# A change to a kernel

A Trainium2 kernel in raw Bass. Each change is traced through the code before it is run; then its result is given, and at the end why.

## The inputs

From the reference program:

~~~python
kernel_name = 'mk_macaron_d1_jaxref_r4_aebc8a'
_drawn_inputs = setup_inputs
def setup_inputs(seed: int=0):
    np.random.seed(seed)
    _w = jnp.asarray
    def _L0_attn_setup():
        import jax, jax.numpy as jnp
        import numpy as np
        NUM_HEADS = 16
        LN_EPS = 1e-05
        FEAT_EPS = 0.0001
        key = jax.random.key(seed)
        ks = jax.random.split(key, 4)
        B, L, D = (2, 512, 256)
        scale = 0.02
        return {'x': jax.random.normal(ks[0], (B, L, D), dtype=jnp.float32), 'Wqkv': jax.random.normal(ks[1], (3 * D, D), dtype=jnp.float32) * scale, 'bqkv': jnp.zeros((3 * D,), dtype=jnp.float32), 'Wout': jax.random.normal(ks[2], (D, D), dtype=jnp.float32) * scale, 'bout': jnp.zeros((D,), dtype=jnp.float32), 'gamma': jnp.ones((D,), dtype=jnp.float32), 'beta': jnp.zeros((D,), dtype=jnp.float32)}
    _L0_attn_in = _L0_attn_setup()
    def _L0_ffn_setup():
        import jax, jax.numpy as jnp
        import numpy as np
        BLOCK = 16
        _GRID = jnp.array([0.0, 0.5, 1.0, 1.5, 2.0, 3.0, 4.0, 6.0], dtype=jnp.float32)
        _MID = jnp.array([0.25, 0.75, 1.25, 1.75, 2.5, 3.5, 5.0], dtype=jnp.float32)
        def fp4_quant_dequant(x):
            shape = x.shape
            xb = x.reshape(shape[:-1] + (shape[-1] // BLOCK, BLOCK))
            scale = jnp.max(jnp.abs(xb), axis=-1, keepdims=True) / 6.0
            scale = jnp.maximum(scale, jnp.float32(1e-12))
            xn = xb / scale
            idx = jnp.searchsorted(_MID, jnp.abs(xn))
            q = _GRID[idx] * jnp.sign(xn) * scale
            return q.reshape(shape)
        def fp4_linear(x, w):
            xq = fp4_quant_dequant(x)
            wq = fp4_quant_dequant(w)
            return jnp.einsum('bsk,nk->bsn', xq, wq)
        key = jax.random.key(seed)
        k1, k2, k3, k4 = jax.random.split(key, 4)
        H, I = (256, 704)
        x = jax.random.normal(k1, (4, 1024, H), dtype=jnp.float32)
        w_gate = jax.random.normal(k2, (I, H), dtype=jnp.float32) * 0.02
        w_up = jax.random.normal(k3, (I, H), dtype=jnp.float32) * 0.02
        w_down = jax.random.normal(k4, (H, I), dtype=jnp.float32) * 0.02
        return {'x': x, 'w_gate': w_gate, 'w_up': w_up, 'w_down': w_down}
    _L0_ffn_in = _L0_ffn_setup()
    _d = {'L0_attn_x': _L0_attn_in['x'], 'L0_attn_Wqkv': _L0_attn_in['Wqkv'], 'L0_attn_bqkv': _L0_attn_in['bqkv'], 'L0_attn_Wout': _L0_attn_in['Wout'], 'L0_attn_bout': _L0_attn_in['bout'], 'L0_attn_gamma': _L0_attn_in['gamma'], 'L0_attn_beta': _L0_attn_in['beta'], 'L0_ffn_w_gate': _L0_ffn_in['w_gate'], 'L0_ffn_w_up': _L0_ffn_in['w_up'], 'L0_ffn_w_down': _L0_ffn_in['w_down']}
    _x0 = _d['L0_attn_x']
    _d['L0_attn_x'] = jax.random.normal(jax.random.fold_in(jax.random.key(seed), 1), (16, 1024, 256), dtype=_x0.dtype)
    del _x0
    return _d
def setup_inputs(seed=0):
    import zlib
    import numpy as np
    out = dict(_drawn_inputs(seed))
    spreads = {'L0_attn_bqkv': (0.0, 0.1),
     'L0_attn_bout': (0.0, 0.1),
     'L0_attn_gamma': (1.0, 0.2),
     'L0_attn_beta': (0.0, 0.1)}
    factors = {'L0_ffn_w_gate': 3.281, 'L0_ffn_w_up': 3.259, 'L0_ffn_w_down': 3.286}
    for name, (base, spread) in spreads.items():
        noise = np.random.default_rng([zlib.crc32(name.encode()), seed]).standard_normal(out[name].shape)
        drawn = base * np.exp(spread * noise) if base else spread * noise
        out[name] = jnp.asarray(drawn.astype(out[name].dtype))
    for name, factor in factors.items():
        out[name] = (out[name] * factor).astype(out[name].dtype)
    return out
~~~

## The kernel

This version passes the check below. Parts that the changes do not touch are left out, as marked.

~~~python
from contextlib import ExitStack
from dataclasses import dataclass
from typing import Callable
import math
import concourse.bass as bass
from concourse import mybir
F32 = mybir.dt.float32
F16 = mybir.dt.float16
BF16 = mybir.dt.bfloat16
I16 = mybir.dt.int16
I32 = mybir.dt.int32
ALU = mybir.AluOpType
ACT = mybir.ActivationFunctionType
AXX = mybir.AxisListType.X
RMAX = bass.bass_isa.ReduceOp.max
P = 128
D = 256
DC = D // P
INNER = 704
SUB = P // 2
BLK = 16
XB = D // BLK
HB = INNER // BLK
HEADS, E = 16, 16
# ... lines 25 to 36 left out
def blocks(ap):
    return ap.rearrange("p (b k) -> p b k", k=BLK)
def over_block(ap, n):
    return ap.unsqueeze(2).to_broadcast([ap.shape[0], n, BLK])
def column(ap, t):
    return ap[:, bass.ds(t, 1)]
def valid(t, n):
# ... lines 44 to 56 stand in the diff
    def loop_end(n_ahead, begin, turn):
        return begin + (N - n_ahead - begin) // turn * turn
# ... lines 59 to 72 stand in the diff
def macaron(nc, x, wqkv, bqkv, wout, bout, gamma, beta, wg, wu, wd, out):
    B, L, _ = x.shape
    N = B * L // P
    CH = L // P
    x_t = x.rearrange("b (c p) d -> (b c) p d", p=P)
    out_t = out.rearrange("b (c p) d -> (b c) p d", p=P)
    with ExitStack() as whole:
# ... lines 80 to 88 left out
        unscale = sbuf("unscale", [P, 4])
# ... lines 90 to 95 left out
        A = attention_constants(sbuf, N)
        area = (nc.sbuf_base + 31) // 32 * 32
        sbuf("stage_area", [P, (nc.sbuf_usable_end - nc.sbuf_base) // 4 - 16])
        def at(name, offset, shape, dt=F32):
            return nc.alloc_sbuf_tensor_at(name, shape, dt, offset=area + offset)
# ... lines 101 to 112 left out
        def _(sp):
# ... lines 114 to 122 left out
            in_order(sp, ffn_step, -5, -4)
            of_attn.load_v(sp, 4, 8)
            in_order(sp, ffn_step, -4, -3)
            of_attn.load_rows(sp)
            in_order(sp, ffn_step, -3, 1)
            in_order(sp, ffn_step, 1, 2)
            of_ffn.turn_hi(sp)
            of_ffn.turn_lo(sp)
# ... lines 131 to 137 stand in the diff
            sp.wait_ge(stored, 16 * N)
        @block.vector
        def _(dve):
            ffn_step = of_ffn_0.vector
# ... lines 142 to 159 left out
            of_attn.powers(dve)
            of_ffn.values(dve, 2)
            in_order(dve, ffn_step, 0, 1)
            of_ffn.lower(dve, 2)
# ... lines 164 to 170 stand in the diff
            ffn_step = of_ffn_0.gpsimd
            of_ffn.gpsimd(pool)
            of_attn.gpsimd(pool)
            in_order(pool, ffn_step, -6, -4)
            of_ffn.quotients(pool, 0)
            of_ffn.quotients(pool, 1)
            in_order(pool, ffn_step, -4, -1)
# ... lines 178 to 265 left out
def prepare_ffn(nc, sem, scratch, wg, wu, wd, wgu_hi, wgu_lo, wd_hi, wd_lo, unscale, ident, ident16, minus_half, eps, minus_one, offsets):
    COLS = DC * INNER
    NB = COLS // BLK
# ... lines 269 to 271 left out
    with ExitStack() as scope:
        names = ("gate", "up", "down")
        taken = 0
        def sb(shape, dt=F32):
            nonlocal taken
            cols = math.prod(shape[1:]) * (1 if dt == F32 else 0.5)
            first, taken = taken, taken + -(-int(cols) // 8) * 8
# ... lines 279 to 281 left out
        scale, inv = [[sb([P, NB]) for _ in names] for _ in range(2)]
        quarter = [sb([P, COLS], I16) for _ in names]
# ... lines 284 to 293 left out
        ps = scope.enter_context(nc.psum_tensor("ps_prep", [P, 5, 1024], F16))
# ... lines 295 to 297 left out
        step, top_ready, top_turned = sem("prep_step"), sem("prep_top"), sem("prep_top_turned")
# ... lines 299 to 354 left out
        def powers(dve, first, end):
            at = slice(first, end)
# ... lines 357 to 386 left out
        for n, dst in ((0, wgu_hi), (1, wgu_lo)):
            for w in GATE_UP:
                for a, b in ((0, RT // 2 + 1), (RT // 2 + 1, RT)):
                    src = [(hi, lo)[n][w][:, t * P:(t + 1) * P] for t in range(a, b)]
                    at = slice(w * INNER + a * SUB, w * INNER + b * SUB)
# ... lines 392 to 400 left out
        def tensor_gate_up(pe):
            for s, (w, n, src, _) in enumerate(sets):
# ... lines 403 to 410 left out
                for j, a in enumerate(src):
                    last = nc.tensor.transpose(ps[:, s % 3, j * P:(j + 1) * P], a, ident16[:])
                last.then_inc(set_turned, 1)
            drained(pe)
        def turn_hi(sp):
            sp.wait_ge(hi_ready, DOWN + 1)
            for t in range(DC):
                at = slice(t * P, (t + 1) * P)
# ... lines 419 to 452 left out
X_AHEAD = 4
W = INNER + D
def ffn_places(**first):
    places, at = {}, 45696
# ... lines 457 to 467 left out
def ffn(nc, S, T, at, N, half, x_sb, x_t, out_t, wgu_hi, wgu_lo, wd_hi, wd_lo, unscale, minus_half, eps, minus_one, offsets,
        x_loaded, attn_added, stored):
    base, round_base = half * N, half * (N + X_AHEAD)
    with ExitStack() as scope:
# ... lines 472 to 474 left out
        def pair(name, shape, dt=F32):
            return [at(f"ffn{half}_{name}{j}", place[name][j], shape, dt) for j in range(2)]
# ... lines 477 to 483 left out
        scale = pair("scale", [P, W // BLK])
        y = sb("y", [P, W])
        quarter = sb("quarter", [P, W], I16)
# ... lines 487 to 506 left out
        def ready(eng, name, t, k=1, per=1):
            eng.wait_ge(S[name], (t + base) * per + k)
        def freed(eng, name, t, bufs, per=1):
            before = t + base - bufs + 1
            if not (isinstance(before, int) and before <= 0):
                eng.wait_ge(S[name], before * per)
# ... lines 513 to 519 left out
        def round_freed(eng, name, r, bufs):
            before = r + X_AHEAD + round_base - bufs + 1
            if not (isinstance(before, int) and before <= 0):
                eng.wait_ge(S[name], before)
        def in_round(r):
            if not valid(r, N) and not valid(r + X_AHEAD, N):
                return None
            return slice(0 if valid(r, N) else INNER, W if valid(r + X_AHEAD, N) else INNER)
        def blocks_in(cols):
            return slice(cols.start // BLK, cols.stop // BLK)
        def load(sp, t):
            if not (isinstance(t, int) and t == 0):
# ... lines 532 to 538 stand in the diff
                load(sp, tl)
            if valid(tx, N):
                ready(sp, "x_split", tx)
                sp.sem_inc(S["turn"], 1)
                freed(sp, "up_done", tx, 2)
                sp.sem_inc(S["turn"], 1)
                sp.dma_start_transpose(xT[par][:], x_hl[par][:]).then_inc(S["xT" + even_odd], 16)
            if valid(th, N):
                ready(sp, "h_split", th)
                sp.sem_inc(S["turn"], 1)
                freed(sp, "down_done", th, 2)
                sp.sem_inc(S["turn"], 1)
                sp.dma_start_transpose(hT[par][:], h_hl[par][:]).then_inc(S["hT" + even_odd], 16)
            if half == 1 and valid(to, N):
# ... lines 553 to 559 stand in the diff
            if valid(th, N):
                ready(dve, "up_done", th)
                ready(dve, "silu", th)
                nc.vector.scalar_tensor_tensor(hx[par][:, 0:INNER], ps_gu[par][:, INNER:2 * INNER], unscale[:, 1:2], silu[:], ALU.mult, ALU.mult).then_inc(S["h"], 1)
            if front:
# ... lines 565 to 568 left out
                nc.vector.tensor_reduce(amax[:, blocks_in(front)], blocks(hx[par][:, front]), AXX, ALU.max, apply_absolute_value=True).then_inc(S["amax"], 1)
            if front:
# ... lines 571 to 573 left out
                at = blocks_in(front)
                nc.vector.tensor_scalar(scale[par][:, at], amax[:, at], 1.0 / (6.0 * HALF_MIN), MIN_SCALE / HALF_MIN, ALU.mult, ALU.max).then_inc(S["scale"], 1)
# ... lines 576 to 587 left out
            if back:
# ... lines 589 to 593 left out
                nc.vector.tensor_scalar(q[oth][:, back].bitcast(I16), odd[:, back].bitcast(I16), TO_CODE, TO_CODE, ALU.add, ALU.subtract).then_inc(S["q"], 1)
            if front:
                round_ready(dve, "inv", i)
                round_freed(dve, "quarter", i, 1)
                nc.vector.tensor_tensor(blocks(y[:, front]), blocks(hx[par][:, front]), over_block(inv[:, at], at.stop - at.start), ALU.mult).then_inc(S["y"], 1)
            if valid(tx, N):
                ready(dve, "x_scale_hi", tx)
                nc.vector.tensor_tensor(x_scale_lo[par][:], scale[par][:, HB:], x_scale_hi[par][:], ALU.subtract).then_inc(S["x_scale_lo"], 1)
            if valid(th - 1, N):
                ready(dve, "h_scale_hi", th - 1)
                nc.vector.scalar_tensor_tensor(h_scale_lo[oth][:], scale[oth][:, 0:HB], h_rpow2[oth][:], h_scale_hi[oth][:], ALU.mult, ALU.subtract).then_inc(S["h_scale_lo"], 1)
            if valid(th, N):
                ready(dve, "h_top", th)
                freed(dve, "h_unscale", th, 2)
                nc.vector.tensor_scalar(h_pow2[par][:].bitcast(I32), h_top[:].bitcast(I32), EXP_MASK, None, ALU.bitwise_and).then_inc(S["h_pow2"], 1)
# ... lines 609 to 615 stand in the diff
                ready(pool, "var", ts)
                freed(pool, "xn", ts, 2)
                nc.gpsimd.tensor_tensor(rstd[oth][:], var[oth][:], eps[:], ALU.add).then_inc(S["var_eps"], 1)
                ready(pool, "var_eps", ts)
                nc.gpsimd.tensor_tensor(rstd[oth][:], rstd[oth][:], minus_half[:, 0:1], ALU.pow).then_inc(S["rstd"], 1)
            if valid(ts, N):
                ready(pool, "rstd", ts)
            if valid(tx, N):
                round_ready(pool, "q", i - 2)
                ready(pool, "x_scale_lo", tx)
                turned_before(pool, "xT", tx, par)
                nc.gpsimd.tensor_tensor(blocks(x_hl[par][:, 0:D]), blocks(q[par][:, INNER:]), over_block(x_scale_hi[par][:], XB), ALU.mult)
            if valid(ts, N):
                nc.gpsimd.tensor_scalar(shift[oth][:], neg_mean[oth][:], 16.0, rstd[oth][:], ALU.mult, ALU.mult).then_inc(S["shift"], 1)
            if valid(tx, N):
                nc.gpsimd.tensor_tensor(blocks(x_hl[par][:, D:]), blocks(q[par][:, INNER:]), over_block(x_scale_lo[par][:], XB), ALU.mult).then_inc(S["x_split"], 1)
            if valid(th, N):
                round_ready(pool, "q", i - 2)
                ready(pool, "h_scale_lo", th)
# ... lines 635 to 641 stand in the diff
            if valid(tg, N):
                ready(act, "gate_done", tg)
                freed(act, "h", tg, 1)
                nc.scalar.activation(silu[:], ps_gu[par][:, 0:INNER], ACT.Silu, scale=unscale[:, 0:1]).then_inc(S["silu"], 1)
            if back:
                round_ready(act, "y", i - 1)
                round_freed(act, "odd", i - 1, 1)
                nc.scalar.activation(quarter[:, back], y[:, back], ACT.Identity, bias=offsets[:, 0:1], scale=4.0 / HALF_MIN).then_inc(S["quarter"], 1)
            if valid(tm, N):
                if half == 1 and isinstance(tm, int) and tm == 0:
                    for even_odd in ("_even", "_odd"):
                        act.wait_ge(T["xT" + even_odd], N * 8)
                if half == 0:
                    act.wait_ge(x_loaded, (tm + 1) * 16)
                else:
                    act.wait_ge(attn_added, tm + 1)
                freed(act, "shift", tm, 2)
                nc.scalar.activation(scaled_x[:], x_sb[:, tm, :], ACT.Copy, scale=-1.0 / (16.0 * D), accum_out=neg_mean[par][:]).then_inc(S["neg_mean"], 1)
            if valid(tm, N):
                ready(act, "neg_mean", tm)
                freed(act, "var_eps", tm, 2)
            if valid(ts, N):
                ready(act, "h_rpow2", ts)
                freed(act, "h_split", ts, 2)
                nc.scalar.activation(h_scale_hi[oth][:], scale[oth][:, 0:HB], ACT.Copy, scale=h_rpow2[oth][:]).then_inc(S["h_scale_hi"], 1)
                nc.scalar.activation(column(h_unscale, ts), h_pow2[oth][:], ACT.Copy, scale=unscale[:, 2:3]).then_inc(S["h_unscale"], 1)
            if valid(tm, N):
                nc.scalar.activation(squares[par][:], x_sb[:, tm, :], ACT.Square, bias=neg_mean[par][:], scale=1.0 / 16.0, accum_out=var[par][:]).then_inc(S["var"], 1)
            if valid(tn, N):
                if half == 1 and isinstance(tn, int) and tn < 2:
                    act.wait_ge(T["v_done"], N)
                    act.wait_ge(T["k_odd"], N + tn - 1)
                ready(act, "shift", tn)
                round_freed(act, "y", i + 1, 2)
            if back:
                round_ready(act, "quarter", i - 1)
                round_freed(act, "q", i - 1, 1)
                if half == 1 and isinstance(i, int) and i == 1 - X_AHEAD:
                    act.wait_ge(T["num_done"], N)
# ... lines 681 to 687 stand in the diff
                    pe.wait_ge(T["kv_first"], N)
                    pe.wait_ge(T["o_ready"], N)
                turned(pe, "xT", tg, par)
                freed(pe, "silu", tg, 2)
                freed(pe, "h", tg, 2)
                terms = [(c, wgu_hi, c % DC) for c in range(2 * DC)] + [(c, wgu_lo, c) for c in range(DC)]
                for s, (a, b) in enumerate(GU_SLICES):
                    for n, (c, w, k) in enumerate(terms):
                        last = nc.tensor.matmul(ps_gu[par][:, a:b], xT[par][:, c, :], w[:, k, a:b], start=(n == 0), stop=(n == len(terms) - 1))
                    if s == 1:
                        last.then_inc(S["gate_done"], 1)
                last.then_inc(S["up_done"], 1)
            if valid(td, N):
                if half == 1 and isinstance(td, int) and td == 0:
                    pe.wait_ge(T["z_gamma"], N)
                turned(pe, "hT", td, par)
                freed(pe, "added", td, 1)
                terms = [(c, wd_hi) for c in range(HLC)] + [(c, wd_lo) for c in range(HIC)]
                for n, (c, w) in enumerate(terms):
                    last = nc.tensor.matmul(ps_down[:, 0:D], hT[par][:, c, :], w[:, c, :], start=(n == 0), stop=(n == len(terms) - 1))
# ... lines 708 to 714 stand in the diff
VW = E + 1
QT = 3 * DC
@dataclass
class Constants:
    w_hi: object
    w_lo: object
    unscale: object
# ... lines 722 to 736 left out
def attention_constants(sbuf, N):
    def sb(name, shape, dt=F32):
        return sbuf("attn_" + name, shape, dt)
    return Constants(sb("w_hi", [P, QT + DC, DC, P], F16), sb("w_lo", [P, QT + DC, DC, P], F16), sb("unscale", [P, 2]), sb("o_scale", [P, 3]), sb("one", [P, 1]),
                     sb("rows", [P, 3, D]), sb("causal", [P, SUB]), sb("diag", [P, DC, 2 * PAIRS]), sb("even", [P, 1]), sb("odd", [P, 1]),
# ... lines 742 to 748 stand in the diff
def attention(nc, S, at, N, x_sb, A, ident, minus_half, eps, F, attn_added, set_up):
    unscale, o_scale, one, rows, causal, diag, even, odd, of_pair, of_pair_eps, eps2, own, ones3, bout3, feat_eps, keep = (
        A.unscale, A.o_scale, A.one, A.rows, A.causal, A.diag, A.even, A.odd, A.of_pair, A.of_pair_eps, A.eps2, A.own, A.ones3, A.bout3, A.feat_eps, A.keep)
    with ExitStack() as scope:
        def sb(name, shape, dt=F32):
            return at("attn_" + name, ATTN_PLACES[name], shape, dt)
        def pair(name, shape, dt=F32):
            return [at(f"attn_{name}{j}", ATTN_PLACES[name][j], shape, dt) for j in range(2)]
# ... lines 757 to 760 left out
        rstd = pair("rstd", [P, 2])
        shift = pair("shift", [P, 1])
        xn = sb("xn", [P, D])
        x_hl = pair("x_hl", [P, 2 * D], F16)
        xT = pair("xT", [P, 2 * DC, P], F16)
        expo = pair("expo", [P, 2 * DC, P])
        q_feat = pair("q_feat", [P, DC, P])
# ... lines 768 to 775 stand in the diff
        before = pair("before", [P, DC, PAIRS, VW])
        den, rden = sb("den", [P, HEADS]), sb("rden", [P, HEADS])
        o = sb("o", [P, D])
        o_hl = pair("o_hl", [P, 2 * D], F16)
        oT = pair("oT", [P, 2 * DC, P], F16)
# ... lines 781 to 784 left out
        ps_sc = psum("ps_sc", [P, 2, DC, 2, 2, SUB])
# ... lines 786 to 788 left out
        def ready(eng, name, t, k=1, per=1):
            eng.wait_ge(S[name], t * per + k)
        def freed(eng, name, t, bufs, per=1):
            before = t - bufs + 1
            if not (isinstance(before, int) and before <= 0):
                eng.wait_ge(S[name], before * per)
        def last_turned(eng, name):
# ... lines 796 to 803 stand in the diff
        def half_state(s):
            return (ps_kT_first, ps_v_second)[s][:, D:D + WIDE]
        def by_head(ap):
# ... lines 807 to 830 stand in the diff
                freed(sp, "proj_done", to, 2)
                sp.sem_inc(S["turn"], 1)
                sp.dma_start_transpose(oT[oth][:], o_hl[oth][:]).then_inc(S["oT" + even_odd], 16)
            if valid(tx, N):
                ready(sp, "x_split", tx)
                sp.sem_inc(S["turn"], 1)
# ... lines 837 to 843 stand in the diff
                if isinstance(ts, int) and ts == 0:
                    dve.wait_ge(S["consts"], CONSTS)
                dve.wait_ge(F["added"], ts + 1)
# ... lines 847 to 849 left out
            if valid(tz, N):
                ready(dve, "proj_done", tz)
                freed(dve, "z_stats", tz, 1)
                if not (isinstance(tz, int) and tz < 2):
                    dve.wait_ge(S["rstd"], tz + 5)
# ... lines 855 to 861 stand in the diff
            if valid(ts, N):
                ready(dve, "sums", ts)
            if valid(ta, N):
# ... lines 865 to 868 left out
            if valid(tz, N):
                nc.vector.bn_aggr(mv[oth][:, 2:4], z_bn6[:]).then_inc(S["z_stats"], 1)
# ... lines 871 to 876 left out
                nc.vector.scalar_tensor_tensor(by_head(before[par][:]), by_head(mid[oth][:]), column(keep, i), by_head(second[:]), ALU.mult, ALU.add).then_inc(S["before"], 1)
# ... lines 878 to 882 left out
                nc.vector.tensor_scalar(den[:].rearrange("p (g h) -> p g h", g=2), num[:, :, :, E], 4.0 * FEAT_EPS, o_scale[:, 2:3], ALU.add, ALU.mult).then_inc(S["den"], 1)
# ... lines 884 to 886 left out
            if valid(tm, N):
                ready(dve, "den", tm)
                nc.vector.reciprocal(rden[:], den[:]).then_inc(S["rden"], 1)
            if valid(tm, N):
# ... lines 891 to 894 left out
                nc.vector.tensor_tensor(o[:].rearrange("p (g h e) -> p g h e", g=2, e=E), num[:, :, :, 0:E],
                                        rden[:].rearrange("p (g h) -> p g h", g=2).unsqueeze(3).to_broadcast([P, 2, HEADS // 2, E]), ALU.mult).then_inc(S["o_ready"], 1)
            if valid(i, N) and not (isinstance(i, int) and i == N - 1):
                ready(dve, "kv_done", i)
                freed(dve, "before", i, 1)
                nc.vector.scalar_tensor_tensor(by_head(second[:]), half_state(1).rearrange("p (h w) -> p h w", w=VW), column(keep, i + 1), own_head(), ALU.mult, ALU.mult).then_inc(S["kv_second"], 1)
            if valid(i, N):
                ready(dve, "kv_done", i)
                freed(dve, "mid", i, 1)
# ... lines 904 to 917 stand in the diff
                pool.wait_ge(set_up, 5)
            if isinstance(tn, int) and tn == 0:
                pool.wait_ge(S["consts"], CONSTS)
# ... lines 921 to 923 left out
            if valid(i, N):
                ready(pool, "feat", i)
                freed(pool, "scores_done", i, 2)
                pool.sem_inc(S["turn"], 1)
                k = expo[par][:, DC:2 * DC, :].rearrange("p c (s t) -> p c s t", s=2)
                nc.gpsimd.tensor_scalar(k_eo[par][:, :, :, 0, :], k, FEAT_EPS, even[:], ALU.add, ALU.mult).then_inc(S["k_even"], 1)
                nc.gpsimd.tensor_scalar(k_eo[par][:, :, :, 1, :], k, FEAT_EPS, odd[:], ALU.add, ALU.mult).then_inc(S["k_odd"], 1)
            if valid(to, N):
                ready(pool, "o_hi", to)
                nc.gpsimd.tensor_tensor(o_hl[par][:, D:], o[:], o_hl[par][:, 0:D], ALU.subtract).then_inc(S["o_split"], 1)
# ... lines 934 to 938 left out
                nc.gpsimd.tensor_tensor(by_head(mid[oth][:]), by_head(before[oth][:]), by_head(first[:]), ALU.add).then_inc(S["mid"], 1)
# ... lines 940 to 950 left out
            if valid(tn, N) or valid(tz, N):
                nc.gpsimd.tensor_tensor(rstd[oth][:, both], mv[oth][:].rearrange("p (s two) -> p s two", two=2)[:, both, 1], eps2[:, both], ALU.add).then_inc(S["var"], 1)
                pool.wait_ge(S["var"], i + 4)
                nc.gpsimd.tensor_tensor(rstd[oth][:, both], rstd[oth][:, both], minus_half[:, both], ALU.pow).then_inc(S["rstd"], 1)
            if valid(tn, N):
                pool.wait_ge(S["rstd"], i + 4)
                pool.sem_inc(S["turn"], 1)
# ... lines 958 to 964 stand in the diff
                ready(act, "o_ready", to)
                turned_before(act, "oT", to, par)
                nc.scalar.activation(o_hl[par][:, 0:D], o[:], ACT.Copy).then_inc(S["o_hi"], 1)
            if valid(i, N):
                ready(act, "feat", i)
                freed(act, "num_done", i, 2)
                nc.scalar.activation(q_feat[par][:], expo[par][:, 0:DC, :], ACT.Identity, bias=feat_eps[:]).then_inc(S["q_feat"], 1)
                for j in range(2):
                    last = nc.scalar.activation(q_rows[par][:, :, j, :], expo[par][:, 0:DC, :], ACT.Identity, bias=of_pair_eps[:, j:j + 1], scale=of_pair[:, j:j + 1])
                last.then_inc(S["q_rows"], 1)
            if valid(tf, N):
# ... lines 976 to 978 left out
                ready(act, "qk_done", tf)
                freed(act, "q_feat", tf, 2)
                freed(act, "q_rows", tf, 2)
                freed(act, "k_odd", tf, 2)
                freed(act, "kT_done", tf, 2)
                nc.scalar.activation(expo[oth][:], ps_qk[:], ACT.Relu, bias=one[:], scale=unscale[:, 1:2]).then_inc(S["relu"], 1)
# ... lines 985 to 994 stand in the diff
                ready(act, "kT_done", i)
                freed(act, "kv_done", i, 1)
                if isinstance(i, int) and i == 0:
                    act.wait_ge(F["h_split"], N)
                nc.scalar.activation(k_nat[:], ps_kT, ACT.Identity, bias=feat_eps[:]).then_inc(S["k_nat"], 1)
            if valid(tn, N):
                ready(act, "shift", tn)
                freed(act, "x_split", tn, 1)
                nc.scalar.activation(xn[:], x_sb[:, tn, :], ACT.Identity, bias=shift[oth][:], scale=rstd[oth][:, 0:1]).then_inc(S["xn"], 1)
            if valid(tn, N):
                ready(act, "xn", tn)
                turned_before(act, "xT", tn, oth)
# ... lines 1007 to 1013 stand in the diff
                if isinstance(tf, int) and tf == 0:
                    pe.wait_ge(S["consts"], CONSTS)
                    pe.wait_ge(S["w_turned"], 64)
                    pe.wait_ge(F["h"], N)
                turned(pe, "xT", tf, oth)
                freed(pe, "feat", tf, 1)
                terms = three_terms(xT[oth])
                for col in range(2 * DC):
                    for n, (aT, w, k) in enumerate(terms):
                        last = nc.tensor.matmul(ps_qk[:, col, :], w[:, col, k], aT, start=(n == 0), stop=(n == len(terms) - 1))
                last.then_inc(S["qk_done"], 1)
            if valid(i, N):
                ready(pe, "feat", i)
                freed(pe, "kv_first", i, 1)
                for c in range(DC):
                    last = nc.tensor.transpose(ps_kT[:, c * P:(c + 1) * P], expo[par][:, DC + c, :], ident[:])
                last.then_inc(S["kT_done"], 1)
            if valid(tf, N):
                if valid(i, N):
                    ready(pe, "v_nat", i)
                    if not (isinstance(i, int) and i == 0):
                        pe.wait_ge(S["kv_second"], i)
                for n, (aT, w, k) in enumerate(terms):
                    last = nc.tensor.matmul(ps_v.rearrange("p (t m) -> p t m", t=DC), aT, w[:, 2 * DC:QT, k], start=(n == 0), stop=(n == len(terms) - 1))
                last.then_inc(S["v_done"], 1)
            if valid(tn, N):
                if isinstance(tn, int) and tn == 0:
                    pe.wait_ge(F["y"], N + X_AHEAD)
                ready(pe, "mid", tn)
# ... lines 1043 to 1049 stand in the diff
                ready(pe, "k_odd", i)
                ready(pe, "q_rows", i)
# ... lines 1052 to 1063 stand in the diff
                            last = nc.tensor.matmul(num[half(s), g, c * PAIRS:(c + 1) * PAIRS, :], q_feat[oth][half(g), c, half(s)], st[oth][half(g), c],
                                                    start=False, stop=True, skip_group_check=True)
                last.then_inc(S["num_done"], 1)
            if valid(i, N):
                for c in range(DC):
# ... lines 1069 to 1075 stand in the diff
                pe.sem_inc(S["turn"], 1)
                ready(pe, "v_nat", i + 1 if valid(tf, N) else i)
                if not valid(tf, N):
                    pe.wait_ge(S["kv_second"], N - 1)
                pe.sem_inc(S["turn"], 1)
                for c in range(DC):
# ... lines 1082 to 1088 stand in the diff
            if valid(to, N):
                if isinstance(to, int) and to == 0:
                    pe.wait_ge(F["added"], N)
                turned(pe, "oT", to, par)
                freed(pe, "z_gamma", to, 1)
                nc.tensor.matmul(ps_z[:, 0:D], ones3[:], bout3[:], start=True, stop=False)
                terms = three_terms(oT[par])
                for n, (aT, w, k) in enumerate(terms):
                    last = nc.tensor.matmul(ps_z[:, 0:D].rearrange("p (t m) -> p t m", t=DC), aT, w[:, QT:, k], start=False, stop=(n == len(terms) - 1))
                last.then_inc(S["proj_done"], 1)
        return Programs(sync_step, vector_step, gpsimd_step, scalar_step, tensor_step)
CONSTS = 14
def prepare_attention(nc, sem, S, scratch, CH, wqkv, bqkv, wout, bout, gamma, beta, ident, top, all_powers_at, A):
    unscale, o_scale, rows, diag, of_pair, eps2, bout3, keep = A.unscale, A.o_scale, A.rows, A.diag, A.of_pair, A.eps2, A.bout3, A.keep
    taken = 0
    def sb(shape, dt=F32):
        nonlocal taken
        cols = math.prod(shape[1:]) * (1 if dt == F32 else 0.5)
        first, taken = taken, taken + -(-int(cols) // 8) * 8
# ... lines 1108 to 1118 left out
    step, top_ready, scaled, split = sem("qkv_step"), sem("qkv_top"), sem("qkv_scaled"), sem("qkv_split")
# ... lines 1120 to 1141 left out
    def turn(sp, k):
# ... lines 1143 to 1145 left out
        at = slice(k // 2 * n, (k // 2 + 1) * n)
# ... lines 1147 to 1167 left out
    def masks(act):
        act.wait_ge(causal_ready, 1)
        for a in range(2):
            at = slice(a * SUB, (a + 1) * SUB)
# ... lines 1172 to 1186 left out
    def tops(dve):
# ... lines 1188 to 1192 left out
        for w, at in enumerate(parts):
            last = nc.vector.tensor_reduce(top[:, w:w + 1], raw_all[:, at], AXX, ALU.max, apply_absolute_value=True)
# ... lines 1195 to 1220 left out
        for w, at in enumerate(parts):
# ... lines 1222 to 1225 left out
        for w, at in enumerate(parts):
# ... lines 1227 to 1269 left out
~~~

## The check

Each version is built for the chip and then run in the instruction-level simulator with its race detector on. The run must end, and the outputs must be finite and agree with the reference within bounds. A version can fail by a data race, a semaphore race, a deadlock, NaN or inf, wrong values, a read of memory that it has not written, or a refusal by the build. The simulator fills memory that was never written with NaN and refuses most reads of bytes that still belong to an earlier tile.

## Change 1, to the kernel above

~~~diff
--- before.py
+++ after.py
@@ -44,13 +44,14 @@
     return not isinstance(t, int) or 0 <= t < n
 TURN = 8
 ATTN_TURN = 4
+PHASES = 4
 def in_order(eng, step, first, end):
     for i in range(first, end):
-        step(eng, i, i % 2)
+        step(eng, i, i % PHASES)
 def in_turns(eng, step, first, end, turn):
     with eng.Fori(first, end - turn + 1, turn) as i:
         for k in range(turn):
-            step(eng, i + k, (first + k) % 2)
+            step(eng, i + k, (first + k) % PHASES)
 FIRST, DEPTH = 12, 6
 def stages(eng, N, ffn_0, attn, ffn_1, ffn_ahead=6):
     first, ahead = FIRST, 4
@@ -59,14 +60,14 @@
     in_turns(eng, ffn_0, first, loop_end(ffn_ahead, first, TURN), TURN)
     in_order(eng, ffn_0, loop_end(ffn_ahead, first, TURN), N + DEPTH - 2 * ahead - 1)
     for k in range(2 * ahead + 1):
-        ffn_0(eng, N + DEPTH - 2 * ahead - 1 + k, (k + 1) % 2)
-        attn(eng, k - ahead, k % 2)
+        in_order(eng, ffn_0, N + DEPTH - 2 * ahead - 1 + k, N + DEPTH - 2 * ahead + k)
+        in_order(eng, attn, k - ahead, k - ahead + 1)
     attn_end = loop_end(ahead, ahead + 1, ATTN_TURN)
     in_turns(eng, attn, ahead + 1, attn_end, ATTN_TURN)
     in_order(eng, attn, attn_end, N + ahead - 7)
     for k in range(7):
-        attn(eng, N + ahead - 7 + k, (N + ahead - 7 + k) % 2)
-        ffn_1(eng, k - 6, k % 2)
+        in_order(eng, attn, N + ahead - 7 + k, N + ahead - 6 + k)
+        in_order(eng, ffn_1, k - 6, k - 5)
     in_order(eng, ffn_1, 1, first)
     in_turns(eng, ffn_1, first, loop_end(6, first, TURN), TURN)
     in_order(eng, ffn_1, loop_end(6, first, TURN), N + DEPTH)
@@ -131,7 +132,7 @@
             in_order(sp, ffn_step, 2, 8)
             for k in range(4):
                 of_attn.turn(sp, k)
-                ffn_step(sp, 8 + k, k % 2)
+                in_order(sp, ffn_step, 8 + k, 9 + k)
             of_ffn.drained(sp)
             of_attn.turned(sp)
             stages(sp, N, ffn_step, of_attn_steps.sync, of_ffn_1.sync, 9)
@@ -164,7 +165,7 @@
             in_order(dve, ffn_step, 1, 3)
             for k in range(9):
                 of_attn.bias(dve, k)
-                ffn_step(dve, 3 + k, (3 + k) % 2)
+                in_order(dve, ffn_step, 3 + k, 4 + k)
             stages(dve, N, ffn_step, of_attn_steps.vector, of_ffn_1.vector)
         @block.gpsimd
         def _(pool):
@@ -532,7 +533,8 @@
                 sp.wait_ge(x_loaded, t * 16)
                 sp.sem_inc(S["turn"], 1)
             sp.dma_start(x_sb[:, t, :], x_t[t]).then_inc(x_loaded, 16)
-        def sync_step(sp, i, par):
+        def sync_step(sp, i, phase):
+            par = phase % 2
             tx, th, tl, to = i + 2, i - 2, i + 9, i - 6
             even_odd = ("_even", "_odd")[par]
             if half == 0 and valid(tl, N):
@@ -553,7 +555,8 @@
                 ready(sp, "added", to)
                 sp.sem_inc(S["turn"], 1)
                 sp.dma_start(out_t[to], x_sb[:, to, :]).then_inc(stored, 16)
-        def vector_step(dve, i, par):
+        def vector_step(dve, i, phase):
+            par = phase % 2
             oth = 1 - par
             th, tx, ta = i, i + X_AHEAD, i - 4
             front, back = in_round(i), in_round(i - 1)
@@ -609,7 +612,8 @@
             if valid(th, N):
                 ready(dve, "h_pow2", th)
                 nc.vector.tensor_scalar(h_rpow2[par][:].bitcast(I32), h_pow2[par][:].bitcast(I32), -1.0, RPOW2_BITS, ALU.mult, ALU.add).then_inc(S["h_rpow2"], 1)
-        def gpsimd_step(pool, i, par):
+        def gpsimd_step(pool, i, phase):
+            par = phase % 2
             th, tx, ts = i - 2, i + 2, i + 5
             oth = 1 - par
             if valid(ts, N):
@@ -635,7 +639,8 @@
                 turned_before(pool, "hT", th, par)
                 nc.gpsimd.tensor_tensor(blocks(h_hl[par][:, 0:INNER]), blocks(q[par][:, 0:INNER]), over_block(h_scale_hi[par][:], HB), ALU.mult)
                 nc.gpsimd.tensor_tensor(blocks(h_hl[par][:, INNER:]), blocks(q[par][:, 0:INNER]), over_block(h_scale_lo[par][:], HB), ALU.mult).then_inc(S["h_split"], 1)
-        def scalar_step(act, i, par):
+        def scalar_step(act, i, phase):
+            par = phase % 2
             oth = 1 - par
             tg, ts, tm, tn = i, i - 1, i + 6, i + 5
             back = in_round(i - 1)
@@ -681,7 +686,8 @@
                 nc.scalar.activation(odd[:, back], quarter[:, back], ACT.Identity, bias=offsets[:, 1:2], scale=HALF_MIN / 4.0).then_inc(S["odd"], 1)
             if valid(tn, N):
                 nc.scalar.activation(hx[oth][:, INNER:], x_sb[:, tn, :], ACT.Identity, bias=shift[oth][:], scale=rstd[oth][:]).then_inc(S["xn"], 1)
-        def tensor_step(pe, i, par):
+        def tensor_step(pe, i, phase):
+            par = phase % 2
             tg, td = i, i - 4
             if valid(tg, N):
                 if half == 1 and isinstance(tg, int) and tg == 0:
@@ -708,7 +714,7 @@
                 last.then_inc(S["down_done"], 1)
         return Programs(sync_step, vector_step, gpsimd_step, scalar_step, tensor_step)
 ATTN_SEMS = ("sums", "stats", "var", "rstd", "shift", "xn", "x_hi", "x_split", "turn", "xT_even", "xT_odd", "qk_done", "relu", "exp", "feat", "k_even", "k_odd",
-             "q_feat", "q_rows", "v_done", "v_nat", "v_eo_even", "v_eo_odd", "kT_done", "k_nat", "scores_done", "masked", "kv_done", "kv_first", "kv_second",
+             "q_feat", "q_rows", "v_done", "v_nat", "kT_done", "k_nat", "scores_done", "masked", "kv_done", "kv_first", "kv_second",
              "mid", "before", "num_done", "den", "rden", "o_ready", "o_hi", "o_split", "oT_even", "oT_odd", "proj_done",
              "z_sums", "z_stats", "z_gamma", "x_beta", "consts", "w_turned")
 PAIRS = P // (2 * E)
@@ -742,7 +748,7 @@
                      sb("of_pair", [P, 2]), sb("of_pair_eps", [P, 2]), sb("eps2", [P, 2]), sb("own", [P, DC, PAIRS]), sb("ones3", [P, P], BF16), sb("bout3", [P, D], BF16),
                      sb("feat_eps", [P, 1]), sb("keep", [P, N]))
 ATTN_PLACES = {"o": 8352, "oT": (1024, 2048), "o_hl": (9376, 4096), "mid": (5632, 6176), "before": (6720, 7264), "first": 7808, "second": 11264, "k_nat": 12352, "zg": 13376,
-               "k_eo": (15104, 17152), "scores": 19200, "v_nat": (23296, 24384), "v_eo": (25472, 27648), "q_feat": (29824, 30848), "q_rows": (31872, 33920),
+               "k_eo": (15104, 17152), "scores": 19200, "v_nat": (23296, 24384, 27648, 28736), "q_feat": (29824, 30848), "q_rows": (31872, 33920),
                "expo": (35968, 38016), "xT": (40064, 41088), "x_hl": (42112, 43136), "xn": 44160,
                "bn6": 45184, "z_bn6": 45216, "mv": (45248, 45280), "rstd": (45376, 45408), "shift": (45440, 45472),
                "den": 45568, "rden": 45632}
@@ -768,8 +774,7 @@
         q_rows = pair("q_rows", [P, DC, 2, P])
         k_eo = pair("k_eo", [P, DC, 2, 2, SUB])
         k_nat = sb("k_nat", [P, D])
-        v_nat = pair("v_nat", [P, 2, HEADS // 2, VW])
-        v_eo = pair("v_eo", [P, 2, 2, HEADS // 2, VW])
+        v_nat = [at(f"attn_v_nat{j}", ATTN_PLACES["v_nat"][j], [P, 2, HEADS // 2, VW]) for j in range(PHASES)]
         scores = sb("scores", [P, 2, DC, 2, 2, SUB])
         first, second = sb("first", [P, DC, PAIRS, VW]), sb("second", [P, DC, PAIRS, VW])
         mid = pair("mid", [P, DC, PAIRS, VW])
@@ -796,8 +801,6 @@
             eng.wait_ge(F[name], N * 8)
         def half(s):
             return slice(s * SUB, (s + 1) * SUB)
-        def quarter(u):
-            return slice(u * SUB // 2, (u + 1) * SUB // 2)
         ps_kT, ps_v = ps_kT_first[:, 0:D], ps_v_second[:, 0:D]
         WIDE = DC * PAIRS * VW
         num = ps_num[:, :, 0:WIDE].rearrange("p g (h w) -> p g h w", w=VW)
@@ -807,24 +810,15 @@
             return ap.rearrange("p c k w -> p (c k) w")
         def own_head():
             return own[:].rearrange("p c k -> p (c k)").unsqueeze(2).to_broadcast([P, DC * PAIRS, VW])
-        def placed(eng, t, par):
-            eng.wait_ge(S[("v_eo_even", "v_eo_odd")[par]], (t - par) * 32 + 64)
         def turned(eng, name, t, par):
             eng.wait_ge(S[name + ("_even", "_odd")[par]], (t - par) * 8 + 16)
         def turned_before(eng, name, t, par):
             if not (isinstance(t, int) and t < 2):
                 turned(eng, name, t - 2, par)
-        def sync_step(sp, i, par):
-            tx, tv, to, oth = i + 3, i + 1, i - 1, 1 - par
+        def sync_step(sp, i, phase):
+            par = phase % 2
+            tx, to, oth = i + 3, i - 1, 1 - par
             even_odd = ("_even", "_odd")[oth]
-            if valid(tv, N):
-                ready(sp, "v_nat", tv)
-                sp.sem_inc(S["turn"], 1)
-                freed(sp, "num_done", tv, 2)
-                sp.sem_inc(S["turn"], 1)
-                for s in range(2):
-                    for a in range(2):
-                        sp.dma_start(v_eo[oth][half(a), s, a], v_nat[oth][half(s), a]).then_inc(S["v_eo" + even_odd], 16)
             if valid(to, N):
                 ready(sp, "o_split", to)
                 sp.sem_inc(S["turn"], 1)
@@ -837,7 +831,8 @@
                 freed(sp, "v_done", tx, 2)
                 sp.sem_inc(S["turn"], 1)
                 sp.dma_start_transpose(xT[oth][:], x_hl[oth][:]).then_inc(S["xT" + even_odd], 16)
-        def vector_step(dve, i, par):
+        def vector_step(dve, i, phase):
+            par = phase % 2
             oth = 1 - par
             ts, tf, tm, tz, ta = i + 4, i + 1, i - 1, i - 3, i - 4
             if valid(ts, N):
@@ -855,7 +850,7 @@
                 nc.vector.bn_stats(z_bn6[:], ps_z[:, 0:D]).then_inc(S["z_sums"], 1)
             if valid(tm, N):
                 ready(dve, "scores_done", tm)
-                nc.vector.tensor_tensor(scores[:].rearrange("p g c s j q -> p (g c s j) q"), ps_sc[:].rearrange("p g c s j q -> p (g c s j) q"),
+                nc.vector.tensor_tensor(scores[:].rearrange("p g c a j q -> p (g c a j) q"), ps_sc[:].rearrange("p g c a j q -> p (g c a j) q"),
                                         causal[:].unsqueeze(1).to_broadcast([P, 4 * PAIRS, SUB]), ALU.mult).then_inc(S["masked"], 1)
             if valid(tz, N):
                 ready(dve, "z_sums", tz)
@@ -904,14 +899,14 @@
                 if isinstance(i, int) and i == 0:
                     last_turned(dve, "hT_even")
                 nc.vector.tensor_tensor(by_head(first[:]), half_state(0).rearrange("p (h w) -> p h w", w=VW), own_head(), ALU.mult).then_inc(S["kv_first"], 1)
-        def gpsimd_step(pool, i, par):
+        def gpsimd_step(pool, i, phase):
+            par = phase % 2
             oth = 1 - par
             tn, tx, tm, to, tb, tz = i + 3, i + 2, i - 1, i - 2, i - 3, i - 3
             if isinstance(i, int) and i == -1:
                 pool.wait_ge(F["q"], N + X_AHEAD)
-                for j in range(2):
+                for j in range(PHASES):
                     nc.gpsimd.memset(v_nat[j][:], 1.0).then_inc(set_up, 1)
-                    nc.gpsimd.memset(v_eo[j][:], 0.0).then_inc(set_up, 1)
             if isinstance(i, int) and i == 1:
                 last_turned(pool, "hT_even")
                 nc.gpsimd.memset(before[0][:], 0.0).then_inc(set_up, 1)
@@ -958,7 +953,8 @@
                 nc.gpsimd.tensor_scalar(shift[oth][:], mv[oth][:, 0:1], -1.0, rstd[oth][:, 0:1], ALU.mult, ALU.mult).then_inc(S["shift"], 1)
             if valid(tb, N):
                 nc.gpsimd.tensor_tensor(x_sb[:, tb, :], x_sb[:, tb, :], rows[:, 2, :], ALU.add).then_inc(S["x_beta"], 1)
-        def scalar_step(act, i, par):
+        def scalar_step(act, i, phase):
+            par = phase % 2
             oth = 1 - par
             tn, tf, to = i + 3, i + 1, i - 2
             if valid(to, N):
@@ -985,10 +981,7 @@
                 if isinstance(tf, int) and tf == 0:
                     act.wait_ge(set_up, 4)
                 ready(act, "v_done", tf)
-                freed(act, "kv_done", tf, 2)
-                if not (isinstance(tf, int) and tf < 2):
-                    placed(act, tf - 2, oth)
-                nc.scalar.activation(v_nat[oth][:].rearrange("p a j w -> p (a j) w")[:, :, 0:E], blocks(ps_v), ACT.Copy, scale=unscale[:, 0:1]).then_inc(S["v_nat"], 1)
+                nc.scalar.activation(v_nat[(phase + 1) % PHASES][:].rearrange("p a j w -> p (a j) w")[:, :, 0:E], blocks(ps_v), ACT.Copy, scale=unscale[:, 0:1]).then_inc(S["v_nat"], 1)
                 ready(act, "relu", tf)
                 nc.scalar.activation(expo[oth][:], expo[oth][:], ACT.Exp, scale=-1.0).then_inc(S["exp"], 1)
             if valid(i, N):
@@ -1007,7 +1000,8 @@
                 nc.scalar.activation(x_hl[oth][:, 0:D - 1], xn[:, 0:D - 1], ACT.Copy).then_inc(S["x_hi"], 1)
         def three_terms(aT):
             return [(aT[:, c], w, c % DC) for c, w in [(c, A.w_hi) for c in range(2 * DC)] + [(c, A.w_lo) for c in range(DC)]]
-        def tensor_step(pe, i, par):
+        def tensor_step(pe, i, phase):
+            par = phase % 2
             oth = 1 - par
             tf, tn, to = i + 1, i - 1, i - 2
             if valid(tf, N):
@@ -1043,7 +1037,6 @@
                 if not (isinstance(tn, int) and tn == 0):
                     pe.wait_ge(S["before"], tn)
                 ready(pe, "q_feat", tn)
-                placed(pe, tn, oth)
                 ready(pe, "masked", tn)
                 freed(pe, "o_ready", tn, 1)
             if valid(i, N):
@@ -1052,12 +1045,12 @@
                 freed(pe, "masked", i, 1)
             if valid(tn, N):
                 for c in range(DC):
-                    for r in range(PAIRS):
-                        for u in range(4):
-                            s, m = u // 2, u % 2
-                            h = c * PAIRS + r % 2 * 2
-                            nc.tensor.matmul(num[quarter(u), r // 2, h:h + 2, :], scores[:, r // 2, c, s, r % 2, quarter(m)], v_eo[oth][:, s, :, c * PAIRS + r, :],
-                                             start=(c == 0 and r % 2 == 0), stop=False, skip_group_check=True)
+                    for g in range(2):
+                        for h in range(PAIRS):
+                            j, a = h // 2, h % 2
+                            for s in range(2):
+                                nc.tensor.matmul(num[half(s), g, c * PAIRS + h, :], scores[half(s), g, c, a, j, :], v_nat[(phase - 1) % PHASES][half(s), a, c * PAIRS + g * 2 + j, :],
+                                                 start=(c == 0 and h == 0), stop=False, skip_group_check=True)
                 for c in range(DC):
                     for s, st in enumerate((before, mid)):
                         for g in range(2):
@@ -1069,7 +1062,7 @@
                     for s in range(2):
                         for a in range(2):
                             for g in range(2):
-                                last = nc.tensor.matmul(ps_sc[half(a), g, c, s], k_eo[par][half(g), c, s, a], q_rows[par][half(g), c, :, half(s)], start=True, stop=True)
+                                last = nc.tensor.matmul(ps_sc[half(s), g, c, a], k_eo[par][half(g), c, s, a], q_rows[par][half(g), c, :, half(s)], start=True, stop=True)
                 last.then_inc(S["scores_done"], 1)
             if valid(i, N):
                 ready(pe, "k_nat", i)
@@ -1082,7 +1075,7 @@
                     for g in range(2):
                         for s in range(2):
                             j = c * PAIRS + g * 2
-                            own_v = v_nat[par][half(s), :, j:j + 2, :].rearrange("p a j w -> p j a w")
+                            own_v = v_nat[phase][half(s), :, j:j + 2, :].rearrange("p a j w -> p j a w")
                             last = nc.tensor.matmul(half_state(s)[half(g), c * PAIRS * VW:(c + 1) * PAIRS * VW].rearrange("p (j a w) -> p j a w", a=2, w=VW),
                                                     k_nat[half(s), c * P + g * SUB:c * P + (g + 1) * SUB], own_v, start=True, stop=True)
                 last.then_inc(S["kv_done"], 1)
~~~

### Trace

1. The hunks in order.
- `PHASES = 4`; `in_order` and `in_turns` pass `i % 4` and `(first + k) % 4`.
- `stages`, the SP prologue and the DVE prologue use `in_order` in place of explicit parities.
- The FFN steps take `phase`, with `par = phase % 2`.
- Semaphores `v_eo_even` and `v_eo_odd` go.
- `ATTN_PLACES`: `v_eo` goes, `v_nat` gets four places.
- `quarter` and `placed` go; so do SP's four `v_eo` DMAs with their waits on `v_nat` and `num_done`.
- The `masked` product renames an axis.
- Pool memsets four `v_nat` instead of two `v_nat` and two `v_eo`.
- ScalarE writes `v_nat[(phase + 1) % PHASES]` without waiting on `kv_done` or `placed`.
- PE drops `placed`; the intra-chunk matmuls read `scores[half(s), ...]` and `v_nat[(phase - 1) % PHASES]`.
- `ps_sc` has s on partitions and a on the free axis.
- The state matmul reads `v_nat[phase]`.

2. Parities. N = 16·1024/128 = 128. The old FFN call had i = 125+k and parity (k+1)%2; 125%4 = 1, whose parity is 1, equal at k = 0. The attention call had i = k-4, parity k%2; -4%4 = 0. The tail has N+ahead-7 = 125. FFN_1 has i = k-6: -6%4 = 2, parity 0. SP's 8+k and DVE's 3+k agree. All parities are unchanged.

3. Does the phase survive the loops? The attention loop runs from 5 in turns of 4, so (5+k)%4 holds each trip; FFN turns of 8 also divide by 4. Any omitted FFN call passing a parity would still work under `phase % 2`.

4. Slots. ScalarE at step i writes token i+1 to (i+1)%4. PE reads token i at `v_nat[phase]` and token i-1 at (phase-1)%4. At i = -1: phase 3, write slot 0. At i = 0: state reads slot 0, write slot 1. At i = 1: intra reads slot 0. At i = 128: phase 0, intra reads slot 3 = 127%4. The names match.

5. Bytes. Each `v_nat` is 2·8·17·4 = 1088 bytes. 23296→24384→25472; 27648→28736→29824, where `q_feat` begins. No overlap. Slots 2 and 3 fill exactly the old `v_eo[1]`.

6. Can ScalarE overwrite a slot still being read? Writing token t at step t-1 replaces t-4, read last by the intra matmul at PE step t-3. Earlier in the same ScalarE step, `freed(act, "num_done", i, 2)` demands `num_done` >= t-2, covering tokens 0 to t-3. The state matmul of t-4 precedes its intra matmul on PE. At t = 4 the count is 2, so token 0 is finished. That wait closes the removed `kv_done` one.

7. Memset count. Four increments still precede `act.wait_ge(set_up, 4)`; `before[0]` still makes five for the pool wait. The ones column reaches PE through `v_nat` after `set_up`. Pool still waits `F["q"]` before memsetting the same region types: slots 0,1 keep the old range, slots 2,3 lie in a range memset at that same point.

8. Handover to `ffn_1`. Places there are partly omitted. Slots 0 and 1 last hold tokens 124 and 125, read at PE steps 125 and 126; their old last reads were state matmuls at steps 126 and 127. Slots 2 and 3 end at steps 127 and 128, no later than old `v_eo[1]`, read for token 127 at step 128. Nothing ends later in PE order than what the old range's waits had to cover.

9. Did SP's removed waits protect something else? The xT transpose keeps `x_split` and `v_done`; oT keeps `o_split` and `proj_done`. `ffn_1` transposes wait `x_split`, which follows `q`, which follows ScalarE's `T["num_done"]` wait of N. No printed line waits on `turn`, so its smaller count is harmless.

10. Score layout. lhsT `k_eo[half(g), c, s, a]` is 64×64, rhs is [64, 2, 64], output `ps_sc[half(s), g, c, a]` is [64, 2, 64]. Keys of half s now sit on half(s), matching `scores[half(s), ...]` and `v_nat[half(s), ...]`. One g takes 2·2·2·64·4 = 2048 bytes, one bank, so row tile g keeps its own bank.

11. Heads. Old r = 2g+j read pair c*4+r and wrote heads c*4+2j+{0,1}. New h = 2j+a reads parity a, pair c*4+2g+j, and writes c*4+h. These are identical. Cross-parity products vanished through zeros in `v_eo`; now a is separate. The mask must be the same in both partition halves: formerly the halves were parities with the same 64 key offsets, so a correct old mask already repeats.

12. Accumulation. For each g and s, `start` is set only at c = 0, h = 0. It clears bank g on the two quadrants of half(s); later heads find clear bits and overwrite, then the `before`/`mid` matmuls with `start=False` add. Both s values clear disjoint quadrants. That gives the right sums.

13. Do different row tiles meet in one bank? Intra matmuls use row tile s, column tile s, bank g. Within them s = 0 and s = 1 write different quadrants. The following state matmuls use row tile g: intra (row 0, columns 0, bank 1) is soon followed by inter (row 1, columns 0, bank 1). The Trainium skill's PSUM page says that two TensorE writes from different row tiles into one bank and quadrant can collide on silicon. Formerly the intra matmuls spanned all rows. This is a real exposure. The tensor engine page also says that matmuls start and complete in program order, so byte order holds; whether the race detector flags this overlap is not shown.

14. Legality. Operands start at partitions 0 or 64 and lhsT and rhs agree; v_nat and scores are both fp32, N = 17 fits. Such 64×64 tiles already serve the state matmul. Removed waits add no cycle; PE's `v_nat` i+1 wait needs `v_done`, issued earlier in the step.

15. Weighing: indices, slots, counts and heads all close. The riskiest new access is the ScalarE write of a reused `v_nat` slot, closed by `freed(act, "num_done", i, 2)`. The remaining doubt is the row-tile change in the `num` banks, which would appear as a bank conflict if it is modelled. A pass is forecast.

Verdict before the run: it passes the check (chance of passing: 70 in 100).

### Result

The version failed with a data race.

~~~text
PsumBankConflict: PSUM bank conflict (core 0): PE WRITE(attn_ps_num) and the earlier PE WRITE(attn_ps_num) both use PSUM bank 6, partitions 0-31, and nothing orders them: the earlier instruction is PE instruction #4660 and engine PE is only synchronized with PE instructions through #4597. PSUM collision: two Tensor Engine matmuls from different row tiles (stationary operands at SBUF partitions 0 and 64, tiling mode 64x64) write the same PSUM bank quadrant (partitions 0-63 and 0-63) without ordering. The PE array runs different row tiles of one tiling mode concurrently; on trn2 this is NRT error 1004 (PSUM_COLLISION) at 4 or more fp32 columns per matmul and silently wrong sums at 1-2 columns.
Prior Instruction I-10355 :  PE Matmult out=[dt.float32@attn_ps_num_set+631:[[1024, 64], [1, 17]]] in=[dt.float32@attn_v_nat0_156_set+255:[[272, 64], [1, 17]], dt.float32@attn_scores_160_set+960:[[1024, 64], [1, 64]]] start_tensor_calc=False stop_tensor_calc=False tile_size=(64, 64) tile_position=(0, 0) 
Current Instruction I-10358 :  PE Matmult out=[dt.float32@attn_ps_num_set+512:[[1024, 64], [1, 68]]] in=[dt.float32@attn_before0_165_set+8704:[[136, 64], [1, 68]], dt.float32@attn_q_feat0_149_set+16384:[[256, 64], [1, 64]]] start_tensor_calc=False stop_tensor_calc=True tile_size=(64, 64) tile_position=(64, 0) 
~~~

## Trying a fix

Step 13 found this. I-10355 is the `s = 0`, `g = 1`, head 7 product (512 + 7·17 = 631) on row tile 0; I-10358 is the `before` product on row tile 64. Both write bank 6, partitions 0-63. PE must wait for the intra products' completion before the state terms.

~~~diff
--- before.py
+++ after.py
@@ -716,5 +716,5 @@
 ATTN_SEMS = ("sums", "stats", "var", "rstd", "shift", "xn", "x_hi", "x_split", "turn", "xT_even", "xT_odd", "qk_done", "relu", "exp", "feat", "k_even", "k_odd",
              "q_feat", "q_rows", "v_done", "v_nat", "kT_done", "k_nat", "scores_done", "masked", "kv_done", "kv_first", "kv_second",
-             "mid", "before", "num_done", "den", "rden", "o_ready", "o_hi", "o_split", "oT_even", "oT_odd", "proj_done",
+             "mid", "before", "intra_done", "num_done", "den", "rden", "o_ready", "o_hi", "o_split", "oT_even", "oT_odd", "proj_done",
              "z_sums", "z_stats", "z_gamma", "x_beta", "consts", "w_turned")
 PAIRS = P // (2 * E)
@@ -1050,6 +1050,8 @@
                             j, a = h // 2, h % 2
                             for s in range(2):
-                                nc.tensor.matmul(num[half(s), g, c * PAIRS + h, :], scores[half(s), g, c, a, j, :], v_nat[(phase - 1) % PHASES][half(s), a, c * PAIRS + g * 2 + j, :],
-                                                 start=(c == 0 and h == 0), stop=False, skip_group_check=True)
+                                last = nc.tensor.matmul(num[half(s), g, c * PAIRS + h, :], scores[half(s), g, c, a, j, :], v_nat[(phase - 1) % PHASES][half(s), a, c * PAIRS + g * 2 + j, :],
+                                                        start=(c == 0 and h == 0), stop=False, skip_group_check=True)
+                last.then_inc(S["intra_done"], 1)
+                ready(pe, "intra_done", tn)
                 for c in range(DC):
                     for s, st in enumerate((before, mid)):
~~~

The last intra matmul raises `intra_done` to `tn + 1`, and PE waits for that before any `before` or `mid` product. Matmuls complete in order, so it covers both row tiles. The next token's intra products already wait for `o_ready`. One semaphore replaces two removed ones, and the self-wait cannot deadlock because its increment precedes it. What remains is the risk of a value or handover fault that the first message hid, notably the left-out mask. Chance of passing: 84 in 100.

The patched version passed the check.

The run confirms that waiting for the intra products' completion removes the conflict and that no other fault shows in the check; the patched version was not run on a chip. The wait cures the fault and gives up the overlap between the intra products and the `before`/`mid` products. That `o_ready` also holds the next token's intra products behind the earlier `num_done` rests on left-out lines, so it is only likely.

## Why change 1 failed

The rule is in the message and on the Trainium skill's PSUM page: different row tiles of one tiling mode may not write one bank × quadrant without synchronisation. Before the change the intra products read `scores[:, ...]` on all 128 rows, so they were not row tiles of the 64×64 mode.

A chip would be harmed: the skill measured error 1004 at 4 or more fp32 columns, and these matmuls write 17 and 68 (this kernel on a chip: not run).

The trace in hindsight. Step 13 found the place but let it go with "so byte order holds". Program order does not stop two row tiles from running at once, and the rule concerns the bank, not the bytes. The PSUM page it cited calls for synchronisation. Between `start=(c == 0 and h == 0), stop=False` and the loop over `(before, mid)` the failing version prints no wait, which settles it. The other mixed pair, s = 1 with g = 0, was open in the same way; the one wait in the patched version covers both.

Step 13 also calls the second group "state matmuls"; they are the `before`/`mid` products. Step 12's "right sums" holds only without the collision. Step 15 then ranked a documented hazard as a doubt about modelling and forecast a pass. The deciding steps on slots, bytes, reuse and heads, 4, 5, 6 and 11, hold, and the run of the patched version showed no second fault.

To carry over. When a matmul's operands take fewer than 128 rows, list its row tile, bank and quadrants and those of every neighbouring matmul that writes the same PSUM bank. Where different row tiles of one tiling mode write one bank × quadrant, require a semaphore wait or an explicit drain that orders them. Queue order and disjoint columns do not replace it.
